# A change to a kernel

A Trainium2 kernel in raw Bass for eight cores. Each change is traced through the code before it is run; then its result is given, and at the end why.

## The inputs

The reference program's inputs, by name, type and shape, before any split over the cores:

~~~text
x: float32 [4, 512, 512]
ctx_1024: float32 [4, 512, 256]
g_xattn: float32 [2]
g_ffn: float32 [2]
L0_xattn_Wq: float32 [128, 256]
L0_xattn_bq: float32 [128]
L0_xattn_Wk: float32 [128, 256]
L0_xattn_bk: float32 [128]
L0_ffn_w_gate_up: float32 [4096, 512]
L0_ffn_w_down: float32 [512, 2048]
L1_xattn_Wq: float32 [512, 2048]
L1_xattn_Wk: float32 [256, 2048]
L1_xattn_Wv: float32 [256, 2048]
L1_xattn_Wo: float32 [2048, 512]
L1_xattn_gq: float32 [128]
L1_xattn_gk: float32 [128]
L1_ffn_gate_w: float32 [512, 8]
L1_ffn_w1: float32 [8, 512, 256]
L1_ffn_b1: float32 [8, 256]
L1_ffn_w2: float32 [8, 256, 512]
L1_ffn_b2: float32 [8, 512]
L1_ffn_shared_w1: float32 [512, 512]
L1_ffn_shared_b1: float32 [512]
L1_ffn_shared_w2: float32 [512, 512]
L1_ffn_shared_b2: float32 [512]
~~~

## The kernel

This version passes the check below. Parts that the changes do not touch are left out, as marked.

~~~python
from contextlib import ExitStack
import numpy as np
from concourse import mybir
F32 = mybir.dt.float32
F32R = mybir.dt.float32r
ALU = mybir.AluOpType
ACT = mybir.ActivationFunctionType
AX_X = mybir.AxisListType.X
CORES = 8
P = 128
B, S, D = 4, 512, 512
N = B * S // CORES
HALVES = S // N
T = N // P
SC = S // P
DC = D // P
CC = 256 // P
INTER = 2048
GCOLS = 256
IC = GCOLS // P
SWIGLU_GROUPS = INTER // GCOLS
H, HD = 16, 128
PAIRS = H // 2
QUADS = H // 4
E = 8
EXPERT_GROUPS = E + 2
EPS = 1e-5
TILE = 1024
COL_BQ, COL_BK, COL_GQ, COL_GK, COL_B1 = 4, 5, 6, 7, 8
NCOL = COL_B1 + EXPERT_GROUPS * IC
RAW_SLOTS, RING = 3, 4
WARM_UP, KEEP_WARM = 7, (6, 5)
SWIGLU_FILL = {
# ... lines 34 to 41 left out
SWIGLU_ORDER = []
# ... lines 43 to 45 left out
EVAC_ORDER = []
# ... lines 47 to 56 left out
HEAD_FILL = [[("V", 0, 0)], [("V", 0, 1), ("V", 0, 2)], [("V", 0, 3)], [("K", 0, t) for t in range(4)],
             [("V", 1, t) for t in range(4)]]
GAP_FILL = [("V", 2, t) for t in range(4)] + [("V", 3, t) for t in range(4)]
KV_TASKS = [x for x in sum(HEAD_FILL, []) + SWIGLU_ORDER + GAP_FILL if x[0] in ("K", "KT", "V")]
GAP_BANKS = [2, 3, 6, 7] + [2, 3, 6, 7, 3, 6, 7, 3]
KV_BANK = [0] + [2 + n % 2 for n in range(1, len(KV_TASKS) - len(GAP_BANKS))] + GAP_BANKS
OUT_FIRST = {h: [(h - 1, t) for t in range(T)] for h in range(1, H)}
for _h, _late in ((9, []), (10, []), (11, []), (12, []), (13, [(8, 1), (9, 1)]), (14, [(10, 1)]), (15, [(11, 1)])):
    OUT_FIRST[_h] = [(_h - 1, 0)] + _late
OUT_LAST = [(12, 1), (13, 1), (15, 0), (14, 1), (15, 1)]
OUT_ORDER = [x for h in range(1, H) for x in OUT_FIRST[h]] + OUT_LAST
QUERY_LEAD = 3
FIRST_RELEASES = {h: [("Wq", h // 2 + 1)] for h in range(1, 12, 2)}
SECOND_RELEASES = {h: [("Wo", h // 2 - 1)] for h in range(3, 10, 2)}
FIRST_RELEASES[14] = [("Wo", 4), ("Wq", 7)]
SECOND_RELEASES[15] = [("Wo", 5)]
ATTENTION_TILES = [("Wq", 1)] + [x for p in range(2, PAIRS) for x in (("Wq", p), ("Wo", p - 2))] + [
    ("Wo", PAIRS - 2), ("Wo", PAIRS - 1)]
EXPERT_TILES = [("w1", 0)] + [x for g in range(1, EXPERT_GROUPS) for x in (("w1", g), ("w2", g - 1))] + [
    ("w2", EXPERT_GROUPS - 1)]
LAST_PARTS = [(t, slice(0, D)) for t in range(T - 1)] + [(T - 1, slice(n * D // 2, (n + 1) * D // 2)) for n in range(2)]
SWIGLU_TILES = [(x[0], x[1]) for x in SWIGLU_ORDER if x[0] in "gud" or (x[0] in ("K", "V") and x[2] == 3)]
TILES = [("V", 0), ("K", 0), ("V", 1)] + SWIGLU_TILES + [("V", 2), ("Wq", 0), ("V", 3)] + ATTENTION_TILES + EXPERT_TILES
TILE_AT = {tile: i for i, tile in enumerate(TILES)}
LO_ON_VECTOR = [tile[0] in ("g", "d", "w2") or tile in (("V", 0), ("K", 1), ("K", 2), ("V", 2)) for tile in TILES]
def lo_count(i):
    return LO_ON_VECTOR[:i + 1].count(LO_ON_VECTOR[i])
def wo_count(h, t):
    return OUT_ORDER.index((h, t)) + 1
def kv_at(task):
    return KV_TASKS.index(task)
def kv_done(n):
    return KV_BANK[:n + 1].count(KV_BANK[n])
def kv_count(kind, task):
    return [x[0] for x in KV_TASKS[:kv_at(task) + 1]].count(kind)
def three(nc, out, a_hi, a_lo, b_hi, b_lo, first, last):
    nc.tensor.matmul(out, a_hi, b_hi, start=first, stop=False)
    nc.tensor.matmul(out, a_hi, b_lo, start=False, stop=False)
    return nc.tensor.matmul(out, a_lo, b_hi, start=False, stop=last)
def expert_parts(g):
    return LAST_PARTS if g == EXPERT_GROUPS - 1 else [(t, slice(0, D)) for t in range(T)]
def f32(ap):
    return ap.bitcast(F32)
def build(nc, x_in, ctx_in, wa_in, wkv_in, wb_in, wc_in, wd_in, cols_in, gate_in, b2_in, out):
    ctx = ExitStack()
    with ctx:
        def sb(name, shape, dt=F32):
            return ctx.enter_context(nc.sbuf_tensor(name, shape, dt))
        def sem(name):
            return ctx.enter_context(nc.semaphore(name))
        X = sb("X", [P, T, D])
        XN = sb("XN", [P, T, D])
        P32 = XN
        RAW = sb("RAW", [P, RAW_SLOTS, TILE])
        SQ = sb("SQ", [P, 512])
        IDENT = sb("IDENT", [P, P])
        COLS = sb("COLS", [P, NCOL])
        GATE_RAW = sb("GATE_RAW", [P, DC, E])
        B2_RAW = sb("B2_RAW", [E + 1, D])
        TRI = sb("TRI", [P, E, E])
        TG = sb("TG", [P, 4])
        GQK = sb("GQK", [P, 1])
        ONE = sb("ONE", [P, 2])
        WARM = sb("WARM", [P, 2])
        ST = sb("ST", [P, T, 6])
        MV = sb("MV", [P, T, 2])
        VE = sb("VE", [P, T])
        RSTD = sb("RSTD", [P, T])
        NHALF = sb("NHALF", [P, 4 * SC])
        NMAX = sb("NMAX", [P, SC])
        SUMS = sb("SUMS", [P, SC])
        RSUM = sb("RSUM", [P, SC])
        NB = sb("NB", [P, T])
        SSK = sb("SSK", [P, SC, 4])
        RK = sb("RK", [P, SC, 4])
        VQ = sb("VQ", [P, 2 * T])
        SQ_Q = sb("SQ_Q", [P, 2 * HD])
        RQ = sb("RQ", [P, 2, 2, T])
        XTh = sb("XTh", [P, DC, N], F32R)
        XTl = sb("XTl", [P, DC, N], F32R)
        W_hi = sb("W_hi", [P, RING, TILE], F32R)
        W_lo = sb("W_lo", [P, RING, TILE], F32R)
        CP = sb("CTX_OR_PROBS", [P, 2, TILE], F32R)
        QH = sb("HIDDEN_OR_QUERIES", [P, 2, 512], F32R)
        KT = sb("KT", [P, H * 2 * S], F32R)
        V012 = sb("V012", [P, 3, 2, SC, 512], F32R)
        with nc.sbuf_tensor("WORK", [P, 4096], F32) as WORK:
            pass
        V3 = sb("V3", [P, 2, SC, 512], F32R)
        PS = ctx.enter_context(nc.psum_tensor("PS", [P, 8, 512], F32))
# ... lines 147 to 149 left out
        def keys(h):
            return KT[:, 2 * S * h:2 * S * h + S], KT[:, 2 * S * h + S:2 * S * (h + 1)]
        def values(q):
            v = V012[:, q] if q < 3 else V3
            return v[:, 0], v[:, 1]
# ... lines 155 to 160 left out
        ln_stat, ln_mv, ln_ve, ln_rstd, ln_xn, ln_tr, ln_hi, ln_lo = (
            sem("ln_" + n) for n in ("stat", "mv", "ve", "rstd", "xn", "tr", "hi", "lo"))
        kv_mm = sem("kv_mm")
        kv_free = {bank: sem(f"kv_free{bank}") for bank in (0, 2, 3, 6, 7)}
        k_sum, k_eps, k_rms, k_norm, v_hi, kt_hi = (sem(n) for n in ("k_sum", "k_eps", "k_rms", "k_norm", "v_hi", "kt_hi"))
        a_qk_mm, a_qk_hi, a_qk_lo, a_e_mm, a_max, a_exp, a_rsum, a_nrm, a_t_mm, a_t_hi, a_t_lo, a_o_mm, a_acc = (
            sem("a_" + n) for n in ("qk_mm", "qk_hi", "qk_lo", "e_mm", "max", "exp", "rsum", "nrm", "t_mm", "t_hi", "t_lo",
                                    "o_mm", "acc"))
        g_mm, u_mm, silu, h32, h_hi, h_lo, d_mm, b_acc = (
            sem("b_" + n) for n in ("g_mm", "u_mm", "silu", "h32", "h_hi", "h_lo", "d_mm", "acc"))
        q_mm, q_cp, q_sq, qt_mm, q_hi, q_lo, vq, rq, s_mm, c_max, c_nb, c_exp, c_rsum, c_nrm, c_t_mm, c_t_hi, c_t_lo = (
            sem("c_" + n) for n in ("q_mm", "q_cp", "q_sq", "qt_mm", "q_hi", "q_lo", "vq", "rq", "s_mm", "max", "nb", "exp", "rsum", "nrm",
                                    "t_mm", "t_hi", "t_lo"))
        pv_mm, o_hi, o_lo, wo_mm, c_acc = (sem("c_" + n) for n in ("pv_mm", "o_hi", "o_lo", "wo_mm", "acc"))
        gate_ld, gate_hi, gate_lo, b2_hi, b2_lo, tri = (sem("d_" + n) for n in ("gate_ld", "gate_hi", "gate_lo", "b2_hi", "b2_lo", "tri"))
        lgt_mm, lgt, lg_mm, lg, gate_exp, gate_step, gates, gt_mm, gt_hi, gt_lo = (
            sem("d_" + n) for n in ("lgt_mm", "lgt", "lg_mm", "lg", "gate_exp", "gate_step", "gates", "gt_mm", "gt_hi", "gt_lo"))
        e1_mm, e32, e_hi, e_lo, e2_mm, d_acc, stored = (
            sem("d_" + n) for n in ("e1_mm", "e32", "e_hi", "e_lo", "e2_mm", "acc", "stored"))
        def tile_source(tile):
            kind, k = tile
            if kind in ("K", "V"):
                return wkv_in[k, "KV".index(kind)]
            if kind in ("g", "u", "d"):
                return wb_in[k, "gud".index(kind)]
            if kind in ("Wq", "Wo"):
                return wc_in[k, ("Wq", "Wo").index(kind)]
            return wd_in[k, ("w1", "w2").index(kind)]
        def tile_done(tile):
            kind, k = tile
            return {"K": (kv_mm, 0), "V": (kv_mm, 0), "g": (g_mm, k + 1), "u": (u_mm, k + 1), "d": (d_mm, T * (k + 1)),
                    "Wq": (q_mm, 2 * k + 2), "Wo": (wo_mm, max(wo_count(2 * k + j, t) for j in range(2) for t in range(T)) if kind == "Wo" else 0), "w1": (e1_mm, IC * (k + 1)),
                    "w2": (e2_mm, T * (k + 1))}[kind] if kind not in ("K", "V") else (kv_mm, kv_at((kind, k, 3)) + 1)
        def raw_of(i):
            slot = (i + 2) % RAW_SLOTS
            return slot, (i + 2) // RAW_SLOTS + (slot > 0)
        def parts(tile):
            slot = TILE_AT[tile] % RING
            return W_hi[:, slot, :], W_lo[:, slot, :]
        def wait_tile(pe, tile):
            i = TILE_AT[tile]
            pe.wait_ge(w_lo[LO_ON_VECTOR[i]], lo_count(i))
        def tile_hi(act, i):
            slot, loads = raw_of(i)
            act.wait_ge(raw_ld[slot], 16 * loads)
            if i >= RING:
                act.wait_ge(*tile_done(TILES[i - RING]))
            nc.scalar.activation(W_hi[:, i % RING, :], RAW[:, slot, :], ACT.Copy).then_inc(w_hi, 1)
        def tile_lo(eng, ops, i):
            eng.wait_ge(w_hi, i + 1)
            ops.tensor_tensor(W_lo[:, i % RING, :], RAW[:, raw_of(i)[0], :], f32(W_hi[:, i % RING, :]),
                              ALU.subtract).then_inc(w_lo[LO_ON_VECTOR[i]], 1)
        def lo_after(eng, ops, tile):
            i = TILE_AT[tile] + RING
            if i < len(TILES) and LO_ON_VECTOR[i] == (ops is nc.vector):
                tile_lo(eng, ops, i)
        def tile_after(act, tile):
            i = TILE_AT[tile] + RING
            if i < len(TILES):
                tile_hi(act, i)
        LN_BANKS = [[0, 1], [4, 5], [4, 5], [4, 5]]
        def ln_stats(dve, k, t):
            nc.vector.bn_stats(ST[:, t, :], X[:, t, :]).then_inc(ln_stat, 1)
            dve.wait_ge(ln_stat, T * k + t + 1)
            nc.vector.bn_aggr(MV[:, t, :], ST[:, t, :]).then_inc(ln_mv, 1)
        def ln_rsqrt(pool, k):
            for t in range(T):
                pool.wait_ge(ln_mv, T * k + t + 1)
                nc.gpsimd.tensor_scalar(VE[:, t:t + 1], MV[:, t, 1:2], EPS, None, ALU.add).then_inc(ln_ve, 1)
                pool.wait_ge(ln_ve, T * k + t + 1)
                nc.gpsimd.tensor_tensor(RSTD[:, t:t + 1], VE[:, t:t + 1], NHALF[:, 0:1], ALU.pow).then_inc(ln_rstd, 1)
        def ln_scale(dve, k, t):
            dve.wait_ge(ln_rstd, T * k + t + 1)
            nc.vector.tensor_scalar(XN[:, t, :], X[:, t, :], MV[:, t, 0:1], RSTD[:, t:t + 1], ALU.subtract,
                                    ALU.mult).then_inc(ln_xn, 1)
        def ln_transpose(pe, k, t):
            pe.wait_ge(ln_xn, T * k + t + 1)
            for c in range(DC):
                last = nc.tensor.transpose(PS[:, LN_BANKS[k][t], c * P:(c + 1) * P], XN[:, t, c * P:(c + 1) * P], IDENT[:, :])
            last.then_inc(ln_tr, 1)
        def ln_tile(k, t):
            rows = slice(t * P, (t + 1) * P)
            return PS[:, LN_BANKS[k][t], :].rearrange("p (c n) -> p c n", c=DC), XTh[:, :, rows], XTl[:, :, rows]
        def ln_hi_part(act, k, t):
            bank, hi, _ = ln_tile(k, t)
            act.wait_ge(ln_tr, T * k + t + 1)
            nc.scalar.activation(hi, bank, ACT.Copy).then_inc(ln_hi, 1)
        def ln_lo_part(dve, k, t):
            bank, hi, lo = ln_tile(k, t)
            dve.wait_ge(ln_hi, T * k + t + 1)
            nc.vector.tensor_tensor(lo, bank, f32(hi), ALU.subtract).then_inc(ln_lo, 1)
# ... lines 252 to 271 left out
        def kv_scalar(act, task):
            kind, q, t = task
            n = kv_at(task)
            act.wait_ge(kv_mm, n + 1)
            bank = PS[:, KV_BANK[n], :]
            if kind == "K":
                nc.scalar.activation(K32[:, t, :], bank, ACT.Copy).then_inc(kv_free[KV_BANK[n]], 1)
            elif kind == "KT":
                nc.scalar.activation(keys(4 * q + t)[0], bank, ACT.Copy, scale=GQK[:, 0:1]).then_inc(kt_hi, 1)
            else:
                nc.scalar.activation(values(q)[0][:, t, :], bank, ACT.Copy).then_inc(v_hi, 1)
        def kv_vector(dve, task):
            kind, q, t = task
            n = kv_at(task)
            bank = PS[:, KV_BANK[n], :]
            if kind == "K":
                dve.wait_ge(kv_free[KV_BANK[n]], kv_done(n))
                if q:
                    dve.wait_ge(k_rms, SC * (q - 1) + t + 1)
                if q or t:
                    dve.wait_ge(k_sum, SC * q + t)
                for h in range(4):
                    k = K32[:, t, h * HD:(h + 1) * HD]
                    last = nc.vector.scalar_tensor_tensor(SQ[:, h * HD:(h + 1) * HD], k, 1.0, k, ALU.mult, ALU.mult,
                                                          accum_out=SSK[:, t, h:h + 1])
                last.then_inc(k_sum, 1)
            elif kind == "KT":
                kh, kl = keys(4 * q + t)
                dve.wait_ge(kt_hi, kv_count("KT", task))
                nc.vector.scalar_tensor_tensor(kl, bank, GQK[:, 0:1], f32(kh), ALU.mult, ALU.subtract).then_inc(
                    kv_free[KV_BANK[n]], 1)
            else:
                vh, vl = values(q)
                dve.wait_ge(v_hi, kv_count("V", task))
                nc.vector.tensor_tensor(vl[:, t, :], bank, f32(vh[:, t, :]), ALU.subtract).then_inc(kv_free[KV_BANK[n]], 1)
        def k_scale(pool, q, t):
            n = SC * q + t + 1
            pool.wait_ge(k_sum, n)
            nc.gpsimd.tensor_scalar(SSK[:, t, :], SSK[:, t, :], HD * EPS, None, ALU.add).then_inc(k_eps, 1)
            pool.wait_ge(k_eps, n)
            nc.gpsimd.tensor_tensor(RK[:, t, :], SSK[:, t, :], NHALF[:, 0:4], ALU.pow).then_inc(k_rms, 1)
            pool.wait_ge(k_rms, n)
            k = K32[:, t, :].rearrange("p (h d) -> p h d", h=4)
            nc.gpsimd.tensor_tensor(k, k, RK[:, t, :].unsqueeze(2).to_broadcast([P, 4, HD]), ALU.mult).then_inc(k_norm, 1)
        AP32 = WORK[:, 0:2048].rearrange("p (t n) -> p t n", t=SC)
        APTh = KT[:, 8192:10240].rearrange("p (c m) -> p c m", c=SC)
        APTl = KT[:, 10240:12288].rearrange("p (c m) -> p c m", c=SC)
        QKh = KT[:, 12288:13312].rearrange("p (j n) -> p j n", j=2)
        QKl = KT[:, 13312:14336].rearrange("p (j n) -> p j n", j=2)
        WAh = KT[:, 14336:14848].rearrange("p (c n) -> p c n", c=CC)
        WAl = KT[:, 14848:15360].rearrange("p (c n) -> p c n", c=CC)
        SIL, H32 = WORK[:, 0:512], WORK[:, 512:1024]
        Hh, Hl = (QH[:, k, :].rearrange("p (i n) -> p i n", i=IC) for k in range(2))
        Qh, Ql = (QH[:, k, :].rearrange("p (h n) -> p h n", h=2) for k in range(2))
        def head_parts(h):
            at = 2 * S * h
            return KT[:, at:at + N], KT[:, at + N:at + 2 * N]
        EH = [[KT[:, 2048 * s + 512 * k:2048 * s + 512 * (k + 1)].rearrange("p (i n) -> p i n", i=IC) for k in range(2)]
              for s in range(2)]
        E32 = [XN[:, t, :] for t in range(T)]
        GWh, GWl = (KT[:, 4096 + 32 * k:4096 + 32 * (k + 1)].rearrange("p (c e) -> p c e", c=DC) for k in range(2))
        B2h, B2l = (KT[0:E + 1, 5120 + 512 * k:5120 + 512 * (k + 1)] for k in range(2))
        GTh, GTl = (KT[0:E + 1, 6144 + N * k:6144 + N * (k + 1)] for k in range(2))
        def expert_bank(g, n):
            return E2_BANK[g % 2] + n if n < T else E2_BANK[1 - g % 2]
        BIAS = [COLS[:, COL_BQ:COL_BQ + 1], COLS[:, COL_BK:COL_BK + 1]]
        A_QK_BANK = [2, 3]
        GATE_BANK, UP_BANK = [6, 4], [7, 5]
        Q_BANK, O_BANK, S_BANK, T_BANK = 2, 3, 4, 6
        LG_BANK, GT_BANK, E1_BANK, E2_BANK = 0, 1, [2, 3], [4, 6]
        Q32 = SQ
        LOG = SQ[:, 0:16].rearrange("p (t e) -> p t e", t=T)
        RANK = SQ[:, 16:32].rearrange("p (t e) -> p t e", t=T)
        GATES = SQ[:, 32:50].rearrange("p (t e) -> p t e", t=T)
        GS = SQ[:, 50:66].rearrange("p (t e) -> p t e", t=T)
        LGT = XN[0:E, 1, 0:N]
        LMAX, GSUM = SQ[:, 66:68], SQ[:, 68:70]
        CMP, CEQ = (SQ[:, 192 + 128 * k:320 + 128 * k].rearrange("p (t e j) -> p t e j", t=T, e=E) for k in range(2))
        with nc.Block() as block:
            @block.sync
            def _(sp):
# ... lines 353 to 373 left out
            def _(pool):
# ... lines 375 to 385 left out
                def tile_after(tile):
                    lo_after(pool, nc.gpsimd, tile)
                def query_rms(p):
                    pool.wait_ge(q_sq, T * (p + 1))
                    nc.gpsimd.tensor_scalar(VQ[:, :], VQ[:, :], HD * EPS, None, ALU.add).then_inc(vq, 1)
                    pool.wait_ge(vq, p + 1)
                    if p >= 2:
                        pool.wait_ge(c_exp, T * 2 * (p - 1))
                    nc.gpsimd.tensor_tensor(RQ[:, p % 2].rearrange("p h t -> p (h t)"), VQ[:, :], NHALF[:, 0:2 * T],
                                            ALU.pow).then_inc(rq, 1)
                ln_rsqrt(pool, 0)
                for i in range(RING):
# ... lines 398 to 427 left out
            def _(act):
                for c in range(CC):
                    act.wait_ge(ctx_ld[c], 16)
                    nc.scalar.activation(CTh[:, c, :], RAW[:, 0, c * S:(c + 1) * S], ACT.Copy).then_inc(ctx_hi, 1)
                act.wait_ge(cols_ld, 16)
                nc.scalar.activation(TG[:, :], COLS[:, 0:4], ACT.Tanh).then_inc(tanh_done, 1)
                tile_hi(act, 0)
                for j in range(2):
                    act.wait_ge(a_qk_mm, j + 1)
                    nc.scalar.activation(QKh[:, j, :], PS[:, A_QK_BANK[j], :], ACT.Identity, bias=BIAS[j]).then_inc(a_qk_hi, 1)
                kv_scalar(act, HEAD_FILL[0][0])
                tile_hi(act, 1)
                for t in range(SC):
                    act.wait_ge(a_max, t + 1)
                    nc.scalar.activation(AP32[:, t, :], PS[:, 4 + t, :], ACT.Exp, bias=NMAX[:, t:t + 1],
                                         accum_out=SUMS[:, t:t + 1]).then_inc(a_exp, 1)
                for t in range(T):
                    ln_hi_part(act, 0, t)
                for task in HEAD_FILL[1]:
                    kv_scalar(act, task)
                for c in range(SC):
                    act.wait_ge(a_t_mm, c + 1)
                    nc.scalar.activation(APTh[:, c, :], PS[:, 4 + c, :], ACT.Copy).then_inc(a_t_hi, 1)
                for task in HEAD_FILL[2]:
                    kv_scalar(act, task)
# ... lines 453 to 460 left out
                tile_after(act, ("K", 0))
                for task in HEAD_FILL[4][1:]:
                    kv_scalar(act, task)
                nc.scalar.activation(WARM[:, 0:1], ONE[:, 0:1], ACT.Silu).then_inc(warm, 1)
                tile_after(act, ("V", 1))
                def hidden_hi(g):
                    act.wait_ge(h32, g + 1)
                    if g:
                        act.wait_ge(d_mm, T * g)
                    nc.scalar.activation(QH[:, 0, :], H32, ACT.Copy).then_inc(h_hi, 1)
                for block_ in EVAC_ORDER:
                    kind, g = block_[:2]
                    if kind == "split":
                        tile_after(act, g)
                    elif kind == "g":
                        act.wait_ge(g_mm, g + 1)
                        if g:
                            act.wait_ge(h32, g)
                        nc.scalar.activation(SIL, PS[:, GATE_BANK[g % 2], :], ACT.Silu).then_inc(silu, 1)
                    elif kind == "u":
                        if g == 0:
                            hidden_hi(0)
                    elif kind == "d":
                        if g + 1 < SWIGLU_GROUPS:
                            hidden_hi(g + 1)
                    else:
                        kv_scalar(act, block_)
                def copy_queries(p, t):
                    act.wait_ge(q_mm, T * p + t + 1)
                    if p:
                        act.wait_ge(q_sq, T * (p - 1) + t + 1)
                    pair = slice(t * 2 * HD, (t + 1) * 2 * HD)
                    nc.scalar.activation(Q32[:, pair], PS[:, Q_BANK, pair], ACT.Copy).then_inc(q_cp, 1)
                def split_queries(p):
                    act.wait_ge(qt_mm, p + 1)
                    if p:
                        act.wait_ge(s_mm, T * 2 * p)
                    nc.scalar.activation(QH[:, 0, :], PS[:, Q_BANK, :], ACT.Copy).then_inc(q_hi, 1)
                def exps(h, t):
                    if h and t == 0:
                        act.wait_ge(c_t_mm, 2 * h)
                    act.wait_ge(c_nb, T * h + t + 1)
                    nc.scalar.activation(P32[:, t, :], PS[:, S_BANK + t, :], ACT.Exp, bias=NB[:, t:t + 1],
                                         scale=RQ[:, h // 2 % 2, h % 2, t:t + 1],
                                         accum_out=SUMS[:, t:t + 1]).then_inc(c_exp, 1)
                def head_hi(h):
                    act.wait_ge(pv_mm, h + 1)
                    nc.scalar.activation(head_parts(h)[0], PS[:, O_BANK, 0:N], ACT.Copy).then_inc(o_hi, 1)
                for task in GAP_FILL[:3]:
                    kv_scalar(act, task)
                for t in range(T):
                    ln_hi_part(act, 2, t)
                kv_scalar(act, GAP_FILL[3])
                tile_after(act, ("V", 2))
                for t in range(T):
                    copy_queries(0, t)
                    kv_scalar(act, GAP_FILL[4 + t])
                split_queries(0)
                act.wait_ge(warm, 1)
                nc.scalar.activation(WARM[:, 0:1], ONE[:, 0:1], ACT.Exp).then_inc(warm, 1)
                kv_scalar(act, GAP_FILL[6])
                tile_after(act, ("Wq", 0))
                exps(0, 0)
                exps(0, 1)
                kv_scalar(act, GAP_FILL[7])
                copy_queries(1, 0)
                tile_after(act, ("V", 3))
                for h in range(H):
                    if h:
                        head_hi(h - 1)
                    for j in range(2):
                        act.wait_ge(c_t_mm, 2 * h + j + 1)
                        if h and j == 0:
                            act.wait_ge(pv_mm, h)
                        nc.scalar.activation(CP[:, 0, 512 * j:512 * (j + 1)], PS[:, T_BANK + j, :], ACT.Copy).then_inc(c_t_hi, 1)
                    for tile in FIRST_RELEASES.get(h, []):
                        tile_after(act, tile)
                    if h == 0:
                        copy_queries(1, 1)
                    if h + 1 < H:
                        exps(h + 1, 0)
                    if 0 < h < H - QUERY_LEAD and h % 2 == 0:
                        copy_queries((h + QUERY_LEAD) // 2, 1)
                    if h + 1 < H:
                        exps(h + 1, 1)
                    if h + QUERY_LEAD < H and h % 2:
                        copy_queries((h + QUERY_LEAD) // 2, 0)
                    for tile in SECOND_RELEASES.get(h, []):
                        tile_after(act, tile)
                    if h % 2 == 0 and h + 2 < H:
                        split_queries(h // 2 + 1)
                    if h == 8:
                        act.wait_ge(gate_ld, 32)
                        act.wait_ge(s_mm, T * 7)
                        nc.scalar.activation(GWh, GATE_RAW[:, :, :], ACT.Copy).then_inc(gate_hi, 1)
                        nc.scalar.activation(B2h, B2_RAW[:, :], ACT.Copy).then_inc(b2_hi, 1)
                head_hi(H - 1)
                act.wait_ge(warm, 2)
                nc.scalar.activation(WARM[:, 0:1], ONE[:, 0:1], ACT.Gelu).then_inc(warm, 1)
                tile_after(act, ("Wo", PAIRS - 2))
                def expert_hi(g):
                    act.wait_ge(e32, IC * (g + 1))
                    if g >= 2:
                        act.wait_ge(e2_mm, T * (g - 1))
                    nc.scalar.activation(EH[g % 2][0].rearrange("p i n -> p (i n)"), E32[g % 2], ACT.Copy).then_inc(e_hi, 1)
                for t in range(T):
                    ln_hi_part(act, 3, t)
                tile_after(act, ("Wo", PAIRS - 1))
                act.wait_ge(lgt_mm, 1)
                nc.scalar.activation(LGT, PS[0:E, GT_BANK, 0:N], ACT.Copy).then_inc(lgt, 1)
                for g in range(EXPERT_GROUPS):
                    if g >= 2:
                        act.wait_ge(e_lo, g - 1)
                    for i in range(IC):
# ... lines 575 to 578 left out
                        nc.scalar.activation(E32[g % 2][:, i * N:(i + 1) * N], PS[:, E1_BANK[g % 2], i * N:(i + 1) * N], ACT.Gelu,
                                             bias=COLS[:, b1:b1 + 1]).then_inc(e32, 1)
                    expert_hi(g)
                    tile_after(act, ("w1", g))
                    if g == 1:
                        act.wait_ge(lg, 1)
                        nc.scalar.activation(LOG, LOG, ACT.Exp).then_inc(gate_exp, 1)
                    if g == 3:
                        act.wait_ge(gt_mm, 1)
                        nc.scalar.activation(GTh, PS[0:E + 1, GT_BANK, 0:N], ACT.Copy).then_inc(gt_hi, 1)
                    if g:
                        tile_after(act, ("w2", g - 1))
            @block.vector
            def _(dve):
# ... lines 593 to 595 left out
                nc.vector.tensor_tensor(WAl.rearrange("p c n -> p (c n)"), RAW[:, 1, 0:512],
                                        f32(WAh.rearrange("p c n -> p (c n)")), ALU.subtract).then_inc(wa_lo, 1)
                for c in range(CC):
                    dve.wait_ge(ctx_hi, c + 1)
                    nc.vector.tensor_tensor(CTl[:, c, :], RAW[:, 0, c * S:(c + 1) * S], f32(CTh[:, c, :]),
                                            ALU.subtract).then_inc(ctx_lo, 1)
                dve.wait_ge(x_ld, 16)
                for t in range(T):
# ... lines 604 to 606 left out
                nc.vector.tensor_scalar(GQK[:, :], COLS[:, COL_GQ:COL_GQ + 1], COLS[:, COL_GK:COL_GK + 1], float(np.sqrt(HD)),
                                        ALU.mult, ALU.mult).then_inc(gqk_done, 1)
                for j in range(2):
                    dve.wait_ge(a_qk_hi, j + 1)
                    nc.vector.scalar_tensor_tensor(QKl[:, j, :], PS[:, A_QK_BANK[j], :], BIAS[j], f32(QKh[:, j, :]),
                                                   ALU.add, ALU.subtract).then_inc(a_qk_lo, 1)
                for t in range(T):
                    ln_scale(dve, 0, t)
                kv_vector(dve, HEAD_FILL[0][0])
                for t in range(SC):
                    dve.wait_ge(a_e_mm, t + 1)
                    nc.vector.tensor_reduce(NMAX[:, t:t + 1], PS[:, 4 + t, :], AX_X, ALU.max, negate=True).then_inc(a_max, 1)
                for t in range(SC):
                    dve.wait_ge(a_exp, t + 1)
                    nc.vector.reciprocal(RSUM[:, t:t + 1], SUMS[:, t:t + 1]).then_inc(a_rsum, 1)
                    dve.wait_ge(a_rsum, t + 1)
                    nc.vector.tensor_scalar(AP32[:, t, :], AP32[:, t, :], RSUM[:, t:t + 1], None, ALU.mult).then_inc(a_nrm, 1)
                for t in range(T):
                    ln_lo_part(dve, 0, t)
                for task in HEAD_FILL[1]:
                    kv_vector(dve, task)
                for c in range(SC):
                    dve.wait_ge(a_t_hi, c + 1)
                    nc.vector.tensor_tensor(APTl[:, c, :], PS[:, 4 + c, :], f32(APTh[:, c, :]), ALU.subtract).then_inc(a_t_lo, 1)
                for task in HEAD_FILL[2]:
                    kv_vector(dve, task)
                tile_lo(dve, nc.vector, 3)
                lo_after(dve, nc.vector, ("V", 0))
                def residual(t, done, value, gate, acc):
                    dve.wait_ge(done, value)
                    nc.vector.scalar_tensor_tensor(X[:, t, :], PS[:, t, :], TG[:, gate:gate + 1], X[:, t, :], ALU.mult,
                                                   ALU.add).then_inc(acc, 1)
                dve.wait_ge(tanh_done, 1)
                for t in range(T):
# ... lines 641 to 648 left out
                    ln_lo_part(dve, 1, t)
                for task in HEAD_FILL[4][:2]:
                    kv_vector(dve, task)
                lo_after(dve, nc.vector, ("K", 0))
                for task in HEAD_FILL[3][2:] + HEAD_FILL[4][2:]:
                    kv_vector(dve, task)
                lo_after(dve, nc.vector, ("V", 1))
                def hidden_lo(g):
                    dve.wait_ge(h_hi, g + 1)
                    nc.vector.tensor_tensor(QH[:, 1, :], H32, f32(QH[:, 0, :]), ALU.subtract).then_inc(h_lo, 1)
                late_keys = [("KT", QUADS - 1, j) for j in (2, 3)]
                for block_ in EVAC_ORDER:
                    kind, g = block_[:2]
                    if block_ in late_keys:
                        continue
                    if kind == "split":
                        lo_after(dve, nc.vector, g)
                    elif kind == "u":
                        dve.wait_ge(silu, g + 1)
                        dve.wait_ge(u_mm, g + 1)
                        if g:
                            dve.wait_ge(h_lo, g)
                        nc.vector.tensor_tensor(H32, SIL, PS[:, UP_BANK[g % 2], :], ALU.mult).then_inc(h32, 1)
                        if g == 0:
                            hidden_lo(0)
                    elif kind == "d":
                        if g + 1 < SWIGLU_GROUPS:
                            hidden_lo(g + 1)
                    elif kind in ("K", "KT"):
                        kv_vector(dve, block_)
                for t in range(T):
                    residual(t, d_mm, T * (SWIGLU_GROUPS - 1) + t + 1, 1, b_acc)
# ... lines 681 to 684 left out
                    ln_scale(dve, 2, t)
                for task in GAP_FILL[:2]:
                    kv_vector(dve, task)
                for t in range(T):
                    ln_lo_part(dve, 2, t)
                for task in GAP_FILL[2:4]:
                    kv_vector(dve, task)
                def query_sums(p, t):
                    n = T * p + t
                    dve.wait_ge(q_cp, n + 1)
                    if p and t == 0:
                        dve.wait_ge(rq, p)
                    if n:
                        dve.wait_ge(q_sq, n)
                    for j in range(2):
                        q = Q32[:, (2 * t + j) * HD:(2 * t + j + 1) * HD]
                        last = nc.vector.scalar_tensor_tensor(SQ_Q[:, j * HD:(j + 1) * HD], q, 1.0, q, ALU.mult, ALU.mult,
                                                              accum_out=VQ[:, j * T + t:j * T + t + 1])
                    last.then_inc(q_sq, 1)
                def queries_lo(p):
                    dve.wait_ge(q_hi, p + 1)
                    nc.vector.tensor_tensor(QH[:, 1, :], PS[:, Q_BANK, :], f32(QH[:, 0, :]), ALU.subtract).then_inc(q_lo, 1)
                def maximum(h, t):
                    n = T * h + t + 1
                    dve.wait_ge(s_mm, n)
                    nc.vector.tensor_reduce(NMAX[:, t:t + 1], PS[:, S_BANK + t, :], AX_X, ALU.max, negate=True).then_inc(c_max, 1)
                    dve.wait_ge(c_max, n)
                    if t == 0:
                        dve.wait_ge(rq, h // 2 + 1)
                    if h:
                        dve.wait_ge(c_exp, n - T)
                    nc.vector.tensor_scalar(NB[:, t:t + 1], NMAX[:, t:t + 1], RQ[:, h // 2 % 2, h % 2, t:t + 1], None,
                                            ALU.mult).then_inc(c_nb, 1)
                def normalise(h):
                    for t in range(T):
                        n = T * h + t + 1
                        dve.wait_ge(c_exp, n)
                        nc.vector.reciprocal(RSUM[:, t:t + 1], SUMS[:, t:t + 1]).then_inc(c_rsum, 1)
                        dve.wait_ge(c_rsum, n)
                        nc.vector.tensor_scalar(P32[:, t, :], P32[:, t, :], RSUM[:, t:t + 1], None, ALU.mult).then_inc(c_nrm, 1)
                def probs_lo(h, j):
                    half = slice(512 * j, 512 * (j + 1))
                    dve.wait_ge(c_t_hi, 2 * h + j + 1)
                    nc.vector.tensor_tensor(CP[:, 1, half], PS[:, T_BANK + j, :], f32(CP[:, 0, half]),
                                            ALU.subtract).then_inc(c_t_lo, 1)
                def head_lo(h):
                    dve.wait_ge(o_hi, h + 1)
                    hi, lo = head_parts(h)
                    nc.vector.tensor_tensor(lo, PS[:, O_BANK, 0:N], f32(hi), ALU.subtract).then_inc(o_lo, 1)
                query_sums(0, 0)
                kv_vector(dve, GAP_FILL[4])
# ... lines 736 to 744 left out
                for h in range(H):
# ... lines 746 to 758 left out
                    if h == 8:
                        dve.wait_ge(gate_hi, 1)
                        nc.vector.tensor_tensor(GWl, GATE_RAW[:, :, :], f32(GWh), ALU.subtract).then_inc(gate_lo, 1)
                        dve.wait_ge(b2_hi, 1)
                        nc.vector.tensor_tensor(B2l, B2_RAW[:, :], f32(B2h), ALU.subtract).then_inc(b2_lo, 1)
                head_lo(H - 1)
                for t in range(T):
# ... lines 766 to 775 left out
                def step(ins):
                    steps[0] += 1
                    ins.then_inc(gate_step, 1)
                    dve.wait_ge(gate_step, steps[0])
# ... lines 780 to 793 left out
                def gate_weights():
                    dve.wait_ge(gate_exp, 1)
                    rows = [P, T, E]
                    step(nc.vector.tensor_tensor(RANK, LOG, RANK, ALU.mult))
                    step(nc.vector.tensor_reduce(GSUM, RANK, AX_X, ALU.add))
                    step(nc.vector.reciprocal(LMAX, GSUM))
                    nc.vector.memset(GATES[:, :, E:E + 1], 1.0)
                    step(nc.vector.tensor_tensor(GATES[:, :, 0:E], RANK, LMAX.unsqueeze(2).to_broadcast(rows), ALU.mult))
                    step(nc.vector.tensor_scalar(GS, GATES[:, :, 0:E], TG[:, 3:4], None, ALU.mult))
                    nc.vector.tensor_copy(GSUM, LMAX).then_inc(gates, 1)
                def expert_lo(g):
                    dve.wait_ge(e_hi, g + 1)
                    nc.vector.tensor_tensor(EH[g % 2][1].rearrange("p i n -> p (i n)"), E32[g % 2],
                                            f32(EH[g % 2][0].rearrange("p i n -> p (i n)")), ALU.subtract).then_inc(e_lo, 1)
                def add_expert(g):
                    for n, (t, part) in enumerate(expert_parts(g)):
                        dve.wait_ge(e2_mm, T * g + n + 1)
                        if g:
                            dve.wait_ge(d_acc, T * (g - 1) + t + 1)
                        gate = TG[:, 3:4] if g in (0, EXPERT_GROUPS - 1) else GS[:, t, g - 1:g]
                        nc.vector.scalar_tensor_tensor(X[:, t, part], PS[:, expert_bank(g, n), part], gate, X[:, t, part],
                                                       ALU.mult, ALU.add).then_inc(d_acc, 1)
# ... lines 816 to 830 left out
            def _(pe):
                def keep_warm(products, bank):
                    for _ in range(products):
                        nc.tensor.matmul(PS[:, bank, 0:P], IDENT[:, :], IDENT[:, :], start=True, stop=True)
# ... lines 835 to 848 left out
                for t in range(SC):
                    rows = slice(t * P, (t + 1) * P)
                    three(nc, PS[:, 4 + t, :], QKh[:, 0, rows], QKl[:, 0, rows], QKh[:, 1, :], QKl[:, 1, :], True,
                          True).then_inc(a_e_mm, 1)
                pe.wait_ge(kv_free[0], 1)
                for t in range(T):
                    ln_transpose(pe, 0, t)
# ... lines 856 to 864 left out
                for t in range(T):
                    pe.wait_ge(ln_lo, T)
                    rows = slice(t * P, (t + 1) * P)
                    for c in range(DC):
# ... lines 869 to 877 left out
                for task in HEAD_FILL[4]:
                    kv_tensor(pe, task)
                pe.wait_ge(ln_lo, T * 2)
                pe.wait_ge(a_acc, T)
                for block_ in SWIGLU_ORDER:
# ... lines 883 to 888 left out
                    if kind == "d":
                        pe.wait_ge(h_lo, g + 1)
                        for t in range(T):
                            rows = slice(t * P, (t + 1) * P)
                            for i in range(IC):
                                last = three(nc, PS[:, t, :], Hh[:, i, rows], Hl[:, i, rows], wh[:, i * D:(i + 1) * D],
                                             wl[:, i * D:(i + 1) * D], g == 0 and i == 0, g == SWIGLU_GROUPS - 1 and i == IC - 1)
                            last.then_inc(d_mm, 1)
                        continue
                    if g >= 2:
                        pe.wait_ge(silu if kind == "g" else h32, g - 1)
                    bank = (GATE_BANK if kind == "g" else UP_BANK)[g % 2]
                    for i in range(IC):
                        for c in range(DC):
                            w = slice(c * GCOLS + i * P, c * GCOLS + (i + 1) * P)
                            last = three(nc, PS[:, bank, i * N:(i + 1) * N], wh[:, w], wl[:, w], XTh[:, c, :], XTl[:, c, :],
                                         c == 0, c == DC - 1)
                    last.then_inc(g_mm if kind == "g" else u_mm, 1)
                def queries(p, t):
                    if t:
                        pe.wait_ge(q_cp, T * p + t)
                    elif p:
                        pe.wait_ge(q_lo, p)
                    wait_tile(pe, ("Wq", p))
                    wh, wl = parts(("Wq", p))
                    rows = slice(t * P, (t + 1) * P)
                    for c in range(DC):
                        w = slice(c * 2 * HD, (c + 1) * 2 * HD)
                        last = three(nc, PS[:, Q_BANK, t * 2 * HD:(t + 1) * 2 * HD], XTh[:, c, rows], XTl[:, c, rows], wh[:, w],
                                     wl[:, w], c == 0, c == DC - 1)
                    last.then_inc(q_mm, 1)
                def queries_t(p):
                    pe.wait_ge(q_cp, T * (p + 1))
                    for j in range(2):
                        for t in range(T):
                            last = nc.tensor.transpose(PS[:, Q_BANK, j * N + t * P:j * N + (t + 1) * P],
                                                       Q32[:, (2 * t + j) * HD:(2 * t + j + 1) * HD], IDENT[:, :])
                    last.then_inc(qt_mm, 1)
                def scores(h):
                    kh, kl = keys(h)
                    pe.wait_ge(q_lo, h // 2 + 1)
                    for t in range(T):
                        if h:
                            pe.wait_ge(c_exp, T * (h - 1) + t + 1)
                        rows = slice(t * P, (t + 1) * P)
                        three(nc, PS[:, S_BANK + t, :], Qh[:, h % 2, rows], Ql[:, h % 2, rows], kh, kl, True, True).then_inc(s_mm, 1)
                def probs_t(h):
                    for j in range(2):
                        if h:
                            pe.wait_ge(c_t_lo, 2 * (h - 1) + j + 1)
                        for c in range(2):
                            for t in range(T):
                                if j == 0:
                                    pe.wait_ge(c_nrm, T * h + t + 1)
                                last = nc.tensor.transpose(PS[:, T_BANK + j, c * N + t * P:c * N + (t + 1) * P],
                                                           P32[:, t, (2 * j + c) * P:(2 * j + c + 1) * P], IDENT[:, :])
                        last.then_inc(c_t_mm, 1)
                def heads_out(h):
                    vh, vl = values(h // 4)
                    d = slice(h % 4 * HD, (h % 4 + 1) * HD)
                    if h:
                        pe.wait_ge(o_lo, h)
                    else:
                        pe.wait_ge(kv_free[O_BANK], KV_BANK.count(O_BANK))
                    for c in range(SC):
                        pe.wait_ge(c_t_lo, 2 * h + c // 2 + 1)
                        last = three(nc, PS[:, O_BANK, 0:N], vh[:, c, d], vl[:, c, d], PTh[:, c, :], PTl[:, c, :], c == 0,
                                     c == SC - 1)
                    last.then_inc(pv_mm, 1)
                def out_product(h, t):
                    wait_tile(pe, ("Wo", h // 2))
                    wh, wl = parts(("Wo", h // 2))
                    w = slice(h % 2 * D, (h % 2 + 1) * D)
                    pe.wait_ge(o_lo, h + 1)
                    rows = slice(t * P, (t + 1) * P)
                    hi, lo = head_parts(h)
                    three(nc, PS[:, t, :], hi[:, rows], lo[:, rows], wh[:, w], wl[:, w], h == 0, h == H - 1).then_inc(wo_mm, 1)
# ... lines 966 to 969 left out
                kv_tensor(pe, GAP_FILL[3])
                pe.wait_ge(kv_free[Q_BANK], KV_BANK.count(Q_BANK))
                for t in range(T):
                    pe.wait_ge(ln_lo, T * 2 + t + 1)
                    queries(0, t)
                    kv_tensor(pe, GAP_FILL[4 + t])
# ... lines 976 to 980 left out
                for bank in (T_BANK, T_BANK + 1):
                    pe.wait_ge(kv_free[bank], KV_BANK.count(bank))
                pe.wait_ge(b_acc, T)
                for h in range(H):
# ... lines 985 to 996 left out
                def expert_in(g):
                    wait_tile(pe, ("w1", g))
                    if g >= 2:
                        pe.wait_ge(e32, IC * (g - 1))
                    wh, wl = parts(("w1", g))
                    for i in range(IC):
                        for c in range(DC):
                            w = slice(c * GCOLS + i * P, c * GCOLS + (i + 1) * P)
                            last = three(nc, PS[:, E1_BANK[g % 2], i * N:(i + 1) * N], wh[:, w], wl[:, w], XTh[:, c, :],
                                         XTl[:, c, :], c == 0, c == DC - 1)
                        last.then_inc(e1_mm, 1)
# ... lines 1008 to 1057 left out
    def chunks(w, n):
        return w.reshape(n, P, -1).transpose(1, 0, 2).reshape(P, -1)
# ... lines 1060 to 1084 left out
def kernel(**inputs):
    import concourse.bacc as bacc
    from concourse.bass_utils import run_bass_kernel_spmd
    nc = bacc.Bacc("TRN2", target_bir_lowering=False, num_devices=CORES)
    cores = layout(inputs)
    args = [nc.dram_tensor(k, v.shape, mybir.dt.from_np(v.dtype), kind="ExternalInput").ap() for k, v in cores[0].items()]
    out = nc.dram_tensor("out", (N, D), F32, kind="ExternalOutput").ap()
    build(nc, *args, out)
    results = run_bass_kernel_spmd(nc, cores, core_ids=list(range(CORES))).results
    return np.concatenate([r["out"] for r in results]).reshape(B, S, D)
~~~

## The check

Each version is built for the chip and then run in the instruction-level simulator with its race detector on. The run must end, and the outputs must be finite and agree with the reference within bounds. A version can fail by a data race, a semaphore race, a deadlock, NaN or inf, wrong values, a read of memory that it has not written, or a refusal by the build. The simulator fills memory that was never written with NaN and refuses most reads of bytes that still belong to an earlier tile. The race detector takes semaphore waits and drains, with what follows from them, as order. Queue order serves between TensorE's matmuls and transposes, except in the row-tile case below; on another engine it does not order a compute instruction's write after an earlier compute instruction's read, whatever the distance. It also counts as data races, when nothing orders them, two engines on one PSUM bank and 32-partition quadrant, reads included; two matmuls from different row tiles of one tiling mode into one bank and quadrant; and two Pool instructions in which different Q7 cores both read or both write the same 16 partitions, the cores being counted from each operand's start partition. A wait on an engine's compute instruction covers its earlier compute instructions. Most reads of SBUF or PSUM bytes last written under another tensor's name are refused, padding included.

## Change 1, to the kernel above

~~~diff
--- before.py
+++ after.py
@@ -168,8 +168,8 @@
                                     "o_mm", "acc"))
         g_mm, u_mm, silu, h32, h_hi, h_lo, d_mm, b_acc = (
             sem("b_" + n) for n in ("g_mm", "u_mm", "silu", "h32", "h_hi", "h_lo", "d_mm", "acc"))
-        q_mm, q_cp, q_sq, qt_mm, q_hi, q_lo, vq, rq, s_mm, c_max, c_nb, c_exp, c_rsum, c_nrm, c_t_mm, c_t_hi, c_t_lo = (
-            sem("c_" + n) for n in ("q_mm", "q_cp", "q_sq", "qt_mm", "q_hi", "q_lo", "vq", "rq", "s_mm", "max", "nb", "exp", "rsum", "nrm",
+        q_mm, q_cp, q_pow, q_sq, qt_mm, q_hi, q_lo, vq, rq, s_mm, c_max, c_nb, c_exp, c_rsum, c_nrm, c_t_mm, c_t_hi, c_t_lo = (
+            sem("c_" + n) for n in ("q_mm", "q_cp", "q_pow", "q_sq", "qt_mm", "q_hi", "q_lo", "vq", "rq", "s_mm", "max", "nb", "exp", "rsum", "nrm",
                                     "t_mm", "t_hi", "t_lo"))
         pv_mm, o_hi, o_lo, wo_mm, c_acc = (sem("c_" + n) for n in ("pv_mm", "o_hi", "o_lo", "wo_mm", "acc"))
         gate_ld, gate_hi, gate_lo, b2_hi, b2_lo, tri = (sem("d_" + n) for n in ("gate_ld", "gate_hi", "gate_lo", "b2_hi", "b2_lo", "tri"))
@@ -320,7 +320,7 @@
         QKl = KT[:, 13312:14336].rearrange("p (j n) -> p j n", j=2)
         WAh = KT[:, 14336:14848].rearrange("p (c n) -> p c n", c=CC)
         WAl = KT[:, 14848:15360].rearrange("p (c n) -> p c n", c=CC)
-        SIL, H32 = WORK[:, 0:512], WORK[:, 512:1024]
+        SIL = WORK[:, 0:512]
         Hh, Hl = (QH[:, k, :].rearrange("p (i n) -> p i n", i=IC) for k in range(2))
         Qh, Ql = (QH[:, k, :].rearrange("p (h n) -> p h n", h=2) for k in range(2))
         def head_parts(h):
@@ -467,7 +467,7 @@
                     act.wait_ge(h32, g + 1)
                     if g:
                         act.wait_ge(d_mm, T * g)
-                    nc.scalar.activation(QH[:, 0, :], H32, ACT.Copy).then_inc(h_hi, 1)
+                    nc.scalar.activation(QH[:, 0, :], PS[:, UP_BANK[g % 2], :], ACT.Copy).then_inc(h_hi, 1)
                 for block_ in EVAC_ORDER:
                     kind, g = block_[:2]
                     if kind == "split":
@@ -488,19 +488,23 @@
                 def copy_queries(p, t):
                     act.wait_ge(q_mm, T * p + t + 1)
                     if p:
-                        act.wait_ge(q_sq, T * (p - 1) + t + 1)
+                        act.wait_ge(qt_mm, p)
                     pair = slice(t * 2 * HD, (t + 1) * 2 * HD)
                     nc.scalar.activation(Q32[:, pair], PS[:, Q_BANK, pair], ACT.Copy).then_inc(q_cp, 1)
+                def square_queries(p, t):
+                    act.wait_ge(q_cp, T * p + t + 1)
+                    if p or t:
+                        act.wait_ge(q_sq, T * p + t)
+                    pair = slice(t * 2 * HD, (t + 1) * 2 * HD)
+                    nc.scalar.activation(SQ_Q[:, :], Q32[:, pair], ACT.Square).then_inc(q_pow, 1)
                 def split_queries(p):
                     act.wait_ge(qt_mm, p + 1)
                     if p:
                         act.wait_ge(s_mm, T * 2 * p)
                     nc.scalar.activation(QH[:, 0, :], PS[:, Q_BANK, :], ACT.Copy).then_inc(q_hi, 1)
                 def exps(h, t):
-                    if h and t == 0:
-                        act.wait_ge(c_t_mm, 2 * h)
                     act.wait_ge(c_nb, T * h + t + 1)
-                    nc.scalar.activation(P32[:, t, :], PS[:, S_BANK + t, :], ACT.Exp, bias=NB[:, t:t + 1],
+                    nc.scalar.activation(PS[:, S_BANK + t, :], PS[:, S_BANK + t, :], ACT.Exp, bias=NB[:, t:t + 1],
                                          scale=RQ[:, h // 2 % 2, h % 2, t:t + 1],
                                          accum_out=SUMS[:, t:t + 1]).then_inc(c_exp, 1)
                 def head_hi(h):
@@ -514,6 +518,7 @@
                 tile_after(act, ("V", 2))
                 for t in range(T):
                     copy_queries(0, t)
+                    square_queries(0, t)
                     kv_scalar(act, GAP_FILL[4 + t])
                 split_queries(0)
                 act.wait_ge(warm, 1)
@@ -524,6 +529,7 @@
                 exps(0, 1)
                 kv_scalar(act, GAP_FILL[7])
                 copy_queries(1, 0)
+                square_queries(1, 0)
                 tile_after(act, ("V", 3))
                 for h in range(H):
                     if h:
@@ -537,14 +543,17 @@
                         tile_after(act, tile)
                     if h == 0:
                         copy_queries(1, 1)
+                        square_queries(1, 1)
                     if h + 1 < H:
                         exps(h + 1, 0)
                     if 0 < h < H - QUERY_LEAD and h % 2 == 0:
                         copy_queries((h + QUERY_LEAD) // 2, 1)
+                        square_queries((h + QUERY_LEAD) // 2, 1)
                     if h + 1 < H:
                         exps(h + 1, 1)
                     if h + QUERY_LEAD < H and h % 2:
                         copy_queries((h + QUERY_LEAD) // 2, 0)
+                        square_queries((h + QUERY_LEAD) // 2, 0)
                     for tile in SECOND_RELEASES.get(h, []):
                         tile_after(act, tile)
                     if h % 2 == 0 and h + 2 < H:
@@ -655,7 +664,7 @@
                 lo_after(dve, nc.vector, ("V", 1))
                 def hidden_lo(g):
                     dve.wait_ge(h_hi, g + 1)
-                    nc.vector.tensor_tensor(QH[:, 1, :], H32, f32(QH[:, 0, :]), ALU.subtract).then_inc(h_lo, 1)
+                    nc.vector.tensor_tensor(QH[:, 1, :], PS[:, UP_BANK[g % 2], :], f32(QH[:, 0, :]), ALU.subtract).then_inc(h_lo, 1)
                 late_keys = [("KT", QUADS - 1, j) for j in (2, 3)]
                 for block_ in EVAC_ORDER:
                     kind, g = block_[:2]
@@ -666,9 +675,8 @@
                     elif kind == "u":
                         dve.wait_ge(silu, g + 1)
                         dve.wait_ge(u_mm, g + 1)
-                        if g:
-                            dve.wait_ge(h_lo, g)
-                        nc.vector.tensor_tensor(H32, SIL, PS[:, UP_BANK[g % 2], :], ALU.mult).then_inc(h32, 1)
+                        up = PS[:, UP_BANK[g % 2], :]
+                        nc.vector.tensor_tensor(up, SIL, up, ALU.mult).then_inc(h32, 1)
                         if g == 0:
                             hidden_lo(0)
                     elif kind == "d":
@@ -691,16 +699,11 @@
                     kv_vector(dve, task)
                 def query_sums(p, t):
                     n = T * p + t
-                    dve.wait_ge(q_cp, n + 1)
+                    dve.wait_ge(q_pow, n + 1)
                     if p and t == 0:
                         dve.wait_ge(rq, p)
-                    if n:
-                        dve.wait_ge(q_sq, n)
-                    for j in range(2):
-                        q = Q32[:, (2 * t + j) * HD:(2 * t + j + 1) * HD]
-                        last = nc.vector.scalar_tensor_tensor(SQ_Q[:, j * HD:(j + 1) * HD], q, 1.0, q, ALU.mult, ALU.mult,
-                                                              accum_out=VQ[:, j * T + t:j * T + t + 1])
-                    last.then_inc(q_sq, 1)
+                    nc.vector.tensor_reduce(VQ.rearrange("p (j t) -> p t j", j=2)[:, t, :],
+                                            SQ_Q.rearrange("p (j d) -> p j d", j=2), AX_X, ALU.add).then_inc(q_sq, 1)
                 def queries_lo(p):
                     dve.wait_ge(q_hi, p + 1)
                     nc.vector.tensor_tensor(QH[:, 1, :], PS[:, Q_BANK, :], f32(QH[:, 0, :]), ALU.subtract).then_inc(q_lo, 1)
@@ -721,7 +724,9 @@
                         dve.wait_ge(c_exp, n)
                         nc.vector.reciprocal(RSUM[:, t:t + 1], SUMS[:, t:t + 1]).then_inc(c_rsum, 1)
                         dve.wait_ge(c_rsum, n)
-                        nc.vector.tensor_scalar(P32[:, t, :], P32[:, t, :], RSUM[:, t:t + 1], None, ALU.mult).then_inc(c_nrm, 1)
+                        if h and t == 0:
+                            dve.wait_ge(c_t_mm, 2 * h)
+                        nc.vector.tensor_scalar(P32[:, t, :], PS[:, S_BANK + t, :], RSUM[:, t:t + 1], None, ALU.mult).then_inc(c_nrm, 1)
                 def probs_lo(h, j):
                     half = slice(512 * j, 512 * (j + 1))
                     dve.wait_ge(c_t_hi, 2 * h + j + 1)
@@ -896,7 +901,7 @@
                             last.then_inc(d_mm, 1)
                         continue
                     if g >= 2:
-                        pe.wait_ge(silu if kind == "g" else h32, g - 1)
+                        pe.wait_ge(silu if kind == "g" else h_lo, g - 1)
                     bank = (GATE_BANK if kind == "g" else UP_BANK)[g % 2]
                     for i in range(IC):
                         for c in range(DC):
@@ -929,7 +934,7 @@
                     pe.wait_ge(q_lo, h // 2 + 1)
                     for t in range(T):
                         if h:
-                            pe.wait_ge(c_exp, T * (h - 1) + t + 1)
+                            pe.wait_ge(c_nrm, T * (h - 1) + t + 1)
                         rows = slice(t * P, (t + 1) * P)
                         three(nc, PS[:, S_BANK + t, :], Qh[:, h % 2, rows], Ql[:, h % 2, rows], kh, kl, True, True).then_inc(s_mm, 1)
                 def probs_t(h):
~~~

### Trace

1. The diff, hunk by hunk.
 - A semaphore `q_pow` is added, in the same place in the name list and the target list.
 - `H32` in WORK disappears. The hidden product lives in `PS[:, UP_BANK[g % 2], :]` (bank 7 for even g, 5 for odd).
 - `hidden_hi` reads that bank.
 - `copy_queries` waits `qt_mm >= p` in place of `q_sq`.
 - `square_queries` is new: ACT reads Q32, writes SQ_Q and increments `q_pow`. It is called after each copy.
 - `exps` loses its `c_t_mm` wait and writes banks 4 and 5 in place.
 - `hidden_lo` reads the up bank. The DVE "u" block writes `up` in place and loses `h_lo`.
 - `query_sums` becomes one reduction from SQ_Q into VQ.
 - `normalise` gains `c_t_mm`, reads PSUM and writes P32.
 - PE "u" waits `h_lo` instead of `h32`; `scores` waits `c_nrm` instead of `c_exp`.

2. Legality of the new operands. The DVE product has one PSUM input (`up`), SIL in SBUF, and an fp32 PSUM output. The Trainium skill's PSUM page allows one PSUM tensor input on VectorE and 4-byte writes, so this is legal. `hidden_lo` also has one PSUM input. `exps` reads and writes PSUM as fp32 on ScalarE, with SUMS in SBUF. `normalise` has one PSUM tensor and an SBUF pointer scalar. No Pool instruction gains a PSUM operand.

3. Shape of the reduction. SQ_Q is [P, 256] viewed as [P, 2, 128]; reducing X gives [P, 2]. VQ is [P, 4], and `"p (j t) -> p t j"` at t gives columns t and 2+t, which are the old `j*T+t`. The values are the same sums of squares, and RQ's `h t` layout matches.

4. Who writes SQ_Q before its first read? `square_queries(0,0)` waits `q_cp >= 1`, then writes all 256 columns; DVE waits `q_pow >= 1`. For (0,1), ACT waits `q_sq >= 1`, so the first reduction has read SQ_Q. For (1,0) it waits 2; for (7,1) it waits 15. Both the overwrite and the previous ACT write are ordered by that round trip.

5. Can `copy_queries(p,t)` overwrite Q32 before ACT's own square of p-1 has read it? Queue order on ACT does not settle this.
 - p=1: ACT has already waited for `c_nb` in `exps(0,0)`. That follows `maximum(0,0)`, which waited `rq >= 1`; Pool's `query_rms(0)` waited `q_sq >= 2`, and DVE waited `q_pow >= 2`.
 - h=5: `copy_queries(4,0)` comes after `exps(6,·)`, whose `c_nb` needs `rq >= 4`, hence `q_sq >= 8` and `q_pow >= 8`. Pair 3's squares are complete.
 - h=11: pair 7 follows `exps(12,·)`, which needs `rq >= 7`, `q_pow >= 14`.
 The t=1 copies come later still. The chain holds at every trip.

6. VQ reuse and the removed `q_sq` wait. `query_sums(p,0)` waits `rq >= p`, so Pool has finished with VQ. The t=1 sums write other columns, and Pool waits for both. SQ_Q is no longer written by DVE, so the removed guard has nothing left to protect.

7. Could the squares deadlock? `square_queries(1,1)` at h=0 needs `q_sq >= 3`, from `query_sums(1,0)`. ACT supplied `q_pow = 3` before the loop. A cycle would need DVE to place that sum behind something awaiting, directly or through another engine, `square_queries(1,1)` or ACT work queued behind it, such as `exps(1,0)`. DVE lines 736 to 758 are left out; nothing printed shows such an order.

8. Scores banks. `exps(h,t)` writes bank 4+t after `c_nb`, and DVE's maximum read of that bank precedes `c_nb`. `normalise` waits `c_exp = 2h+t+1`. PE's next scores wait `c_nrm = 2(h-1)+t+1`: h=1 waits 1 and 2, h=8 waits 15 and 16, h=15 waits 29 and 30. ACT on bank 5 beside DVE on bank 4 is no collision.

9. P32 overwrite, now by DVE. For h=1, `normalise` waits `c_t_mm >= 2`; for h=15, 30: both transposes of the previous head are read. The t=1 write follows that wait on the same engine. For h=0, XN's readers were the `ln_transpose(2,·)` instructions; DVE's `ln_lo_part(2,·)` waited `ln_hi`, which follows `ln_tr`. SUMS is rewritten by `exps(h+1,t)` only after `c_nb`, which needs `s_mm` of h+1, which needs `c_nrm` of h. That covers the reciprocal.

10. Cycle through `c_nrm`? `scores(h+1)` now needs `normalise(h)`, which needs `probs_t(h-1)`. The earlier code needed that too, through `exps(h)`. A cycle remains only if DVE runs `maximum(h+1)` ahead of `normalise(h)`. The loop body is left out, but `normalise(h)` becomes ready before scores of h+1 exist, so that order would be odd.

11. Hidden product. g=0: DVE writes bank 7 after `silu` and `u_mm`, `hidden_hi(0)` waits `h32 >= 1`, and `hidden_lo(0)` waits `h_hi >= 1`. u(2) on PE waits `h_lo >= 1`; u(3) waits 2; u(7) waits 6, which is `hidden_lo(5)` in bank 5. DVE's product for g+1 uses the other bank, so the removed `h_lo` wait is replaced by the PE wait. `hidden_lo(g-2)` needs d(g-3); the order of d and u on PE (SWIGLU_ORDER) is left out.

12. Other users of banks 5 and 7. GAP_BANKS has 12 entries against 8 GAP_FILL tasks, so the last four K/V tasks of SWIGLU_ORDER use banks 2, 3, 6, 7. One therefore writes bank 7, where group 6's product now stays until `hidden_lo(6)`. If it follows d(6) on PE, `pe.wait_ge(h_lo, g + 1)` with value 7 closes it. If it precedes d(6) with only an `h32` wait, it races. The position and `kv_tensor` are left out, so this stays open. GAP_FILL and the LN banks 4 and 5 come after d(7), which waited `h_lo >= 8`.

13. Other residue: V3 reuses WORK's bytes, and SIL's last read precedes `h32 = 8`, which ACT has awaited. ln 3's use of banks 4 and 5 follows `normalise(15)` through `ln_xn`.

14. Weighing. Every printed chain closes. The riskiest new access is the bank-7 product beside a late K/V task, closed by d(6)'s `h_lo` wait if the task sits after it; a race there is the main alternative, and a deadlock through unseen DVE order is second. The expected result is a pass.

Verdict before the run: it passes the check (chance of passing: 75 in 100).

### Result

The version passed the check. It also gave the right result on a Trainium2 chip.

## Why change 1 passed

A near version failed with a data race:

~~~text
PsumBankConflict: PSUM bank conflict (core 0): PE WRITE(PS) and the earlier Activation WRITE(PS) both use PSUM bank 3, partitions 0-31, and nothing orders them: the earlier instruction is Activation instruction #135 and engine PE is only synchronized with Activation instructions through #134.
Prior Instruction I-780 : ACT Activation wait:S[c_q_sq]>=3 out=[dt.float32@PS_set+1792:[[4096, 128], [1, 256]]] in=[dt.float32@SQ_set+256:[[512, 128], [1, 256]], 0, 1, 0] func=ActivationFunctionType.Square  update:S[c_q_pow]++1
[cut]
~~~

From that version to this one (the hunks that bear on the fault; 8 others are left out):

~~~diff
--- before.py
+++ after.py
@@ -131,4 +131,5 @@
         RK = sb("RK", [P, SC, 4])
         VQ = sb("VQ", [P, 2 * T])
+        SQ_Q = sb("SQ_Q", [P, 2 * HD])
         RQ = sb("RQ", [P, 2, 2, T])
         XTh = sb("XTh", [P, DC, N], F32R)
@@ -340,6 +341,4 @@
         LG_BANK, GT_BANK, E1_BANK, E2_BANK = 0, 1, [2, 3], [4, 6]
         Q32 = SQ
-        def query_powers(p, t):
-            return PS[:, O_BANK, 2 * HD:4 * HD] if p else PS[:, S_BANK + t, 0:2 * HD]
         LOG = SQ[:, 0:16].rearrange("p (t e) -> p t e", t=T)
         RANK = SQ[:, 16:32].rearrange("p (t e) -> p t e", t=T)
@@ -493,12 +492,10 @@
                     pair = slice(t * 2 * HD, (t + 1) * 2 * HD)
                     nc.scalar.activation(Q32[:, pair], PS[:, Q_BANK, pair], ACT.Copy).then_inc(q_cp, 1)
+                def square_queries(p, t):
                     act.wait_ge(q_cp, T * p + t + 1)
-                    if p == 0:
-                        act.wait_ge(ln_lo, T * 2 + t + 1)
-                    else:
+                    if p or t:
                         act.wait_ge(q_sq, T * p + t)
-                        if p == 1 and t == 0:
-                            act.wait_ge(kv_free[O_BANK], KV_BANK.count(O_BANK))
-                    nc.scalar.activation(query_powers(p, t), Q32[:, pair], ACT.Square).then_inc(q_pow, 1)
+                    pair = slice(t * 2 * HD, (t + 1) * 2 * HD)
+                    nc.scalar.activation(SQ_Q[:, :], Q32[:, pair], ACT.Square).then_inc(q_pow, 1)
                 def split_queries(p):
                     act.wait_ge(qt_mm, p + 1)
@@ -545,12 +544,15 @@
                     if h == 0:
                         copy_queries(1, 1)
+                        square_queries(1, 1)
                     if h + 1 < H:
                         exps(h + 1, 0)
                     if 0 < h < H - QUERY_LEAD and h % 2 == 0:
                         copy_queries((h + QUERY_LEAD) // 2, 1)
+                        square_queries((h + QUERY_LEAD) // 2, 1)
                     if h + 1 < H:
                         exps(h + 1, 1)
                     if h + QUERY_LEAD < H and h % 2:
                         copy_queries((h + QUERY_LEAD) // 2, 0)
+                        square_queries((h + QUERY_LEAD) // 2, 0)
                     for tile in SECOND_RELEASES.get(h, []):
                         tile_after(act, tile)
@@ -703,5 +704,5 @@
                         dve.wait_ge(rq, p)
                     nc.vector.tensor_reduce(VQ.rearrange("p (j t) -> p t j", j=2)[:, t, :],
-                                            query_powers(p, t).rearrange("p (j d) -> p j d", j=2), AX_X, ALU.add).then_inc(q_sq, 1)
+                                            SQ_Q.rearrange("p (j d) -> p j d", j=2), AX_X, ALU.add).then_inc(q_sq, 1)
                 def queries_lo(p):
                     dve.wait_ge(q_hi, p + 1)
~~~

The squares of the queries could most easily have broken it: they moved from DVE to ACT and need a buffer between the engines. This version uses SBUF: `nc.scalar.activation(SQ_Q[:, :], Q32[:, pair], ACT.Square).then_inc(q_pow, 1)`. `q_pow` orders DVE's read, and `act.wait_ge(q_sq, T * p + t)` orders the next overwrite. No printed PE line touches SQ_Q.

The near version put pair 1 and later in `PS[:, O_BANK, 2 * HD:4 * HD]`. The message's offset 1792 is 3·512 + 256, bank 3, and `S[c_q_sq]>=3` gives p = 1, t = 1. The PE instruction is cut; it is likely `heads_out(0)`, which writes `PS[:, O_BANK, 0:N]`. Its printed waits are `kv_free[O_BANK]` and `c_t_lo`; neither covers that Square. With N = 256 the columns would be disjoint, but the check, and the Trainium skill's PSUM page, forbid two engines on one bank and quadrant at once. That rule decides the near failure; the message reports the missing order. `SQ_Q` removes the PSUM access itself.

The in-place scores are kept by `pe.wait_ge(c_nrm, T * (h - 1) + t + 1)`, and the in-place hidden product by `h_lo` in place of `h32` on PE. These protections are read from the code; removing either was not run. The chip's right result is reported separately from the simulator's pass.

The trace in hindsight. Step 4 decided the squares: it closed SQ_Q with `q_pow` and `q_sq`, though it did not remark that staying out of PSUM also avoids PE. Steps 8 and 11 closed the two in-place PSUM products.

Step 10 is too strong in "A cycle remains only if DVE runs `maximum(h+1)` ahead of `normalise(h)`": any DVE instruction ahead of `normalise(h)` that waits for PE work queued behind `scores(h+1)` would also close one. The recounted numbers of the other steps agree with the code.

Steps 7, 10, 11 and 12 rested on left-out queue orders. The pass settles that no deadlock occurred and that the late bank-7 task was ordered for the detector; it does not show by which line.

To carry over. When an intermediate handed from ACT to DVE is given a home, check every other engine's use of that home; in PSUM, check the whole bank and quadrant, since disjoint columns do not separate a PE write from an ACT write.
